# A change to a kernel

A Trainium2 kernel in raw Bass. Each change is traced through the code before it is run; then its result is given, and at the end why.

## The inputs

From the reference program:

~~~python
kernel_name = 'mk_audio_tower_d1_tok_audfeat256_r4_81ca60'
~~~

The reference program's inputs, by name, type and shape:

~~~text
x: float32 [16, 750, 64]
L0_tok_W_in: float32 [2, 64, 64]
L0_tok_b_in: float32 [2, 64]
L0_tok_W_out: float32 [2, 64, 64]
L0_tok_b_out: float32 [2, 64]
L0_tok_core_diag: float32 [64]
L0_tok_conv_filter: float32 [15]
L0_attn_ln_g: float32 [64]
L0_attn_ln_b: float32 [64]
L0_attn_fwd_w_ih: float32 [192, 64]
L0_attn_fwd_w_hh: float32 [192, 64]
L0_attn_fwd_b_ih: float32 [192]
L0_attn_fwd_b_hh: float32 [192]
L0_attn_rev_w_ih: float32 [192, 64]
L0_attn_rev_w_hh: float32 [192, 64]
L0_attn_rev_b_ih: float32 [192]
L0_attn_rev_b_hh: float32 [192]
L0_attn_gate_w: float32 [64, 128]
L0_attn_gate_b: float32 [64]
L0_attn_out_w: float32 [64, 64]
L0_attn_out_b: float32 [64]
L0_ffn_Wq_pk: float32 [64, 512]
L0_ffn_pk_keys: float32 [2, 64, 8, 32]
L0_ffn_Wq: float32 [64, 512]
L0_ffn_keys_table: float32 [32768, 64]
L0_ffn_values_table: float32 [32768, 64]
L0_ffn_Wo: float32 [512, 64]
~~~

## The kernel

This version passes the check below. Parts that the changes do not touch are left out, as marked.

~~~python
from contextlib import ExitStack
import numpy as np
import concourse.bass as bass
from concourse import mybir
ALU = mybir.AluOpType
ACT = mybir.ActivationFunctionType
AX_X = mybir.AxisListType.X
F32 = mybir.dt.float32
U32 = mybir.dt.uint32
B, T_IN, D = 16, 750, 64
TAPS, STRIDE = 15, 2
T = (T_IN - 1) // STRIDE + 1
PAD = TAPS // 2
PAIRS = B // 2
H, K, NK = 8, 16, 64
TT = 125
NT = T // TT
BLK = T_IN // TT
EPS = 1e-5
LOWEST = -3.0e38
HK = H * K
SEGMENTS = []
for _a in range(K):
    _nb = K // (_a + 1)
    if SEGMENTS and SEGMENTS[-1][2] == _nb:
        SEGMENTS[-1][1] += 1
    else:
        SEGMENTS.append([_a, 1, _nb])
CAND = sum(na * nb for _, na, nb in SEGMENTS)
GROUP = 5
NG = TT // GROUP
FIELDS = [
    ("ident", 128), ("mean", 128), ("vecs", 4 + 3 + TAPS + 3), ("gatew", 64), ("diff", 64),
    ("pickrev", 64), ("outw", 64), ("mask8", H), ("iota", CAND), ("causal", T + TT),
    ("headoff", H), ("wq", 512), ("wo", 512),
]
EARLY = [
    ("win0", 128), ("win1", 128), ("wout1", 128), ("wout0", 128), ("wih", 192), ("whh", 192),
    ("bih", 192), ("bhh", 192), ("dirsel", 2 * B), ("wqpkT", 256), ("keys", 1024),
]
WIDTH = sum(w for _, w in FIELDS)
EARLY_WIDTH = sum(w for _, w in EARLY)
V_BTOK, V_CORE, V_LNG, V_LNB, V_FILT = 0, 4, 5, 6, 7
V_GATEB = V_FILT + TAPS
V_OUTB = V_GATEB + 1
V_EPS = V_OUTB + 1
def fields(tensor, names):
    views, at = {}, 0
    for name, width in names:
        views[name] = tensor[:, at:at + width]
        at += width
    return views
def build(nc, x, pack, early, table, out):
    resid = nc.dram_tensor("resid", (B, D, T), F32).ap()
    with ExitStack() as ctx:
        cst = ctx.enter_context(nc.sbuf_tensor("cst", [128, WIDTH], F32))
        hist = ctx.enter_context(nc.sbuf_tensor("hist", [128, T, B], F32))
        keymat = ctx.enter_context(nc.sbuf_tensor("keymat", [64, 1024], F32))
        ps = ctx.enter_context(nc.psum_tensor("ps", [128, 8, 512], F32))
        col = fields(cst, FIELDS)
        with ExitStack() as until_gru:
            def sb(name, shape):
                return until_gru.enter_context(nc.sbuf_tensor(name, shape, F32))
# ... lines 64 to 72 left out
def token_mixer(nc, x, packs, csts, col, core, steps, resid, ps):
    vec = col["vecs"]
    with ExitStack() as ctx:
        def sb(name, shape):
            return ctx.enter_context(nc.sbuf_tensor(name, shape, F32))
        def sem(name):
            return ctx.enter_context(nc.semaphore(name))
# ... lines 80 to 114 left out
        def _(sp):
            for dst, src in zip(csts, packs):
                sp.dma_start(dst[:], src[:]).then_inc(s_cst, 16)
            with sp.Fori(0, PAIRS // 2) as g:
                for u in range(2):
                    sp.wait_ge(s_tr, g * 2 + (u + 1))
                    for half in range(2):
                        src = x[bass.ds(g * 2 + (u + 8 * half), 1)].rearrange("o (p k) d -> p (o k) d", k=BLK)
                        sp.dma_start(xin[u][:, :, half, :], src).then_inc(s_x[u], 16)
        @block.tensor
        def _(pe):
            pe.wait_ge(s_cst, 32)
            nc.tensor.nop().then_inc(s_tr, 2)
            banks = [ps[:, 4 * u:4 * u + 4, :] for u in range(2)]
            def layer(g, u, k, weight, src):
                for j in range(2):
                    mm = nc.tensor.matmul(banks[u][:, 2 + j, 0:T], weight, src[:, j * T:(j + 1) * T],
                                          start=True, stop=True)
                mm.then_inc(s_mm, 1)
            def stat(u, bank, src):
                nc.tensor.matmul(banks[u][:, bank, 0:T], col["mean"], src[:, :],
                                 start=True, stop=True).then_inc(s_stat, 1)
            with pe.Fori(0, PAIRS // 2) as g:
                for u in range(2):
                    pe.wait_ge(s_x[u], g * 32 + 32)
                    pe.wait_ge(s_xn, g * 2 + (u + 1))
                    for k in range(BLK):
                        tr = nc.tensor.transpose(banks[u][:, k // 3, (k % 3) * TT:(k % 3 + 1) * TT],
                                                 xin[u][:, k].rearrange("p a d -> p (a d)"), col["ident"][0:TT, 0:TT])
                    tr.then_inc(s_tr, 1)
                for u in range(2):
                    pe.wait_ge(s_xT, g * 2 + (u + 1))
                    layer(g, u, 0, col["win0"], xT[u])
                for u in range(2):
                    pe.wait_ge(s_th, g * 8 + (u + 1))
                    layer(g, u, 1, col["win1"], one[u])
                for u in range(2):
                    pe.wait_ge(s_sq, g * 2 + (u + 1))
                    layer(g, u, 2, col["wout1"], one[u])
                for u in range(2):
                    pe.wait_ge(s_th, g * 8 + (4 + u + 1))
                    layer(g, u, 3, col["wout0"], two[u])
                for u in range(2):
                    pe.wait_ge(s_nrm, g * 6 + (u + 1))
                    stat(u, 0, hT[u])
                for u in range(2):
                    pe.wait_ge(s_csq, g * 4 + (u + 1))
                    stat(u, 1, sq[u])
                for u in range(2):
                    pe.wait_ge(s_nrm, g * 6 + (2 + u + 1))
                    stat(u, 0, nrm[u])
                for u in range(2):
                    pe.wait_ge(s_csq, g * 4 + (2 + u + 1))
                    stat(u, 1, sq[u])
        @block.scalar
        def _(act):
            act.wait_ge(s_cst, 32)
            nc.scalar.activation(core[:], vec[:, V_CORE:V_CORE + 1], ACT.Abs).then_inc(s_setup, 1)
            act.wait_ge(s_pad, 4)
            with act.Fori(0, PAIRS // 2) as g:
                def tanh(g, u, k, dst):
                    act.wait_ge(s_mm, g * 8 + (2 * k + u + 1))
                    src = ps[:, 4 * u + 2:4 * u + 4, 0:T]
                    nc.scalar.activation(dst.rearrange("p (a b) -> p a b", a=2), src, ACT.Tanh,
                                         bias=vec[:, V_BTOK + k:V_BTOK + k + 1]).then_inc(s_th, 1)
                for u in range(2):
                    tanh(g, u, 0, one[u][:, :])
                for u in range(2):
                    tanh(g, u, 1, two[u][:, :])
                for u in range(2):
                    tanh(g, u, 2, two[u][:, :])
                for u in range(2):
                    act.wait_ge(s_cen, g * 4 + (u + 1))
                    tanh(g, u, 3, padded[u][:, PAD:PAD + T_IN])
                for v in range(2):
                    for u in range(2):
                        act.wait_ge(s_cen, g * 4 + (2 + 2 * v + u + 1))
                        nc.scalar.activation(sq[u][:, :], cen[u][:, :], ACT.Square).then_inc(s_csq, 1)
                    for u in range(2):
                        act.wait_ge(s_stat, g * 8 + (4 * v + 2 + u + 1))
                        nc.scalar.activation(sd[u][:, :], ps[:, 4 * u + 1, 0:T], ACT.Sqrt,
                                             bias=vec[:, V_EPS:V_EPS + 1]).then_inc(s_sd, 1)
                for u in range(2):
                    act.wait_ge(s_xn, g * 2 + (2 + u + 1))
                    nc.scalar.copy(steps[0:64, :, bass.ds(g * 2 + u, 1)], xn[u][0:64, :].unsqueeze(2))
                    nc.scalar.copy(steps[64:128, :, bass.ds(g * 2 + (u + B), 1)], xn[u][0:64, ::-1].unsqueeze(2))
                    nc.scalar.copy(steps[0:64, :, bass.ds(g * 2 + (u + 8), 1)], xn[u][64:128, :].unsqueeze(2)).then_inc(s_put, 1)
        @block.gpsimd
        def _(pool):
            for u in range(2):
                nc.gpsimd.memset(padded[u][:, 0:PAD], 0.0).then_inc(s_pad, 1)
                nc.gpsimd.memset(padded[u][:, PAD + T_IN:], 0.0).then_inc(s_pad, 1)
            with pool.Fori(0, PAIRS // 2) as g:
                for u in range(2):
                    pool.wait_ge(s_xn, g * 2 + (2 + u + 1))
                    nc.gpsimd.tensor_copy(steps[64:128, :, bass.ds(g * 2 + (u + 8 + B), 1)], xn[u][64:128, ::-1].unsqueeze(2)).then_inc(s_put2, 1)
                    for half in range(2):
                        pool.dma_start(resid[bass.ds(g * 2 + (u + 8 * half), 1)].rearrange("o d t -> (o d) t"),
                                       res[u][64 * half:64 * half + 64, :]).then_inc(s_res[u], 16)
                for u in range(2):
                    pool.wait_ge(s_res[u], g * 32 + 32)
                    pool.sem_inc(s_free, 1)
        @block.vector
        def _(dve):
# ... lines 219 to 221 left out
            dve.wait_ge(s_setup, 1)
            nc.vector.nop().then_inc(s_xn, 2)
            nc.vector.nop().then_inc(s_cen, 2)
            nc.vector.nop().then_inc(s_put, 2)
            nc.vector.nop().then_inc(s_put2, 2)
            nc.vector.nop().then_inc(s_free, 2)
            dve.wait_ge(s_pad, 4)
            with dve.Fori(0, PAIRS // 2) as g:
# ... lines 230 to 236 left out
                for u in range(2):
                    dve.wait_ge(s_th, g * 8 + (2 + u + 1))
                    nc.vector.scalar_tensor_tensor(one[u][:, :], two[u][:, :], core[:], two[u][:, :],
                                                   ALU.mult, ALU.mult).then_inc(s_sq, 1)
                for k in range(TAPS):
                    for u in range(2):
# ... lines 243 to 245 left out
                        if k == 0:
                            dve.wait_ge(s_th, g * 8 + (6 + u + 1))
                            nc.vector.tensor_scalar(hT[u][:, :], taps, f, None, ALU.mult).then_inc(done, 1)
                        else:
                            dve.wait_ge(s_dve, g * (2 * TAPS) + (2 * (k - 1) + u + 1))
                            nc.vector.scalar_tensor_tensor(hT[u][:, :], taps, f, hT[u][:, :],
                                                           ALU.mult, ALU.add).then_inc(done, 1)
                for v in range(2):
                    for u in range(2):
# ... lines 255 to 261 left out
                    for u in range(2):
# ... lines 263 to 267 left out
                        nc.vector.tensor_tensor((nrm, xn)[v][u][:, :], cen[u][:, :], sd[u][:, :],
                                                ALU.mult).then_inc(s_nrm, 1)
                    if v == 0:
                        for u in range(2):
# ... lines 272 to 274 left out
                for u in range(2):
                    dve.wait_ge(s_nrm, g * 6 + (4 + u + 1))
                    dve.wait_ge(s_dve, g * (2 * TAPS) + (2 * TAPS - 2 + u + 1))
                    nc.vector.tensor_scalar(xn[u][:, :], xn[u][:, :], vec[:, V_LNG:V_LNG + 1], vec[:, V_LNB:V_LNB + 1],
                                            ALU.mult, ALU.add).then_inc(s_xn, 1)
UNROLL = 22
def gru(nc, col, steps, states, ps):
    N = 2 * B
    with ExitStack() as ctx:
        def sb(name, shape):
            return ctx.enter_context(nc.sbuf_tensor(name, shape, F32))
        def sem(name):
            return ctx.enter_context(nc.semaphore(name))
# ... lines 288 to 303 left out
        part = [ctx.enter_context(nc.sbuf_tensor(f"bias_part{i}", [128, 4, 64], BF16)) for i in range(3)]
        bias = ctx.enter_context(nc.sbuf_tensor("bias", [128, 4, 64], BF16))
        which = ctx.enter_context(nc.sbuf_tensor("which", [128, N], BF16))
        s_b = sem("g_bias_chain")
        BIAS_LINKS = 11
# ... lines 309 to 312 left out
        assert rounds * UNROLL == T - 1 and UNROLL % 2 == 0
        def run(eng, step):
            step(0, 0, True)
            with eng.Fori(0, rounds) as i:
                for j in range(UNROLL):
                    step(i * UNROLL + (j + 1), (j + 1) % 2, False)
        @block.tensor
        def _(pe):
            def step(s, k, first):
                xs = steps[:, bass.ds(s, 1), :].rearrange("p o b -> p (o b)")
                bank = [ps[0:64, 4 * k + q, 0:N] for q in range(4)]
                def add_bias(q):
                    return nc.tensor.matmul(bank[(0, 1, 3, 2)[q]], bias[:, q, :], which[:], start=True,
                                            stop=(first and q == 3))
                def add_input(q, gate, stop):
                    return nc.tensor.matmul(bank[q], wih[gate], xs, start=False, stop=stop)
                add_bias(2)
                add_input(3, 2, True)
                add_bias(0)
                mr = add_input(0, 0, first)
                mn = add_bias(3)
                add_bias(1)
                mz = add_input(1, 1, first)
                if first:
                    mr.then_inc(s_r, 1)
                    mn.then_inc(s_n, 1)
                    mz.then_inc(s_z, 1)
                    return
                pe.wait_ge(s_h, s * 2)
                nc.tensor.matmul(bank[0], whh[0], hmov[:, 1 - k, :], start=False, stop=True).then_inc(s_r, 1)
                nc.tensor.matmul(bank[2], whh[2], hmov[:, 1 - k, :], start=False, stop=True).then_inc(s_n, 1)
                nc.tensor.matmul(bank[1], whh[1], hmov[:, 1 - k, :], start=False, stop=True).then_inc(s_z, 1)
            pe.wait_ge(s_b, BIAS_LINKS)
            run(pe, step)
        @block.scalar
        def _(act):
            def step(s, k, first):
                act.wait_ge(s_r, s + 1)
                nc.scalar.activation(r[:, k, :], ps[0:64, 4 * k, 0:N], ACT.Sigmoid).then_inc(s_rs, 1)
                act.wait_ge(s_z, s + 1)
                nc.scalar.activation(z[:, k, :], ps[0:64, 4 * k + 1, 0:N], ACT.Sigmoid).then_inc(s_zs, 1)
                act.wait_ge(s_pre, s + 1)
                nc.scalar.activation(n[:, k, :], npre[:, k, :], ACT.Tanh).then_inc(s_ns, 1)
            run(act, step)
        @block.vector
        def _(dve):
            count = [0]
            def link(ins):
                count[0] += 1
                ins.then_inc(s_b, 1)
                dve.wait_ge(s_b, count[0])
            bih, bhh = (col[w].rearrange("p (g d) -> p g d", g=3) for w in ("bih", "bhh"))
            nc.vector.tensor_tensor(total[:, 0:2, :], bih[:, 0:2, :], bhh[:, 0:2, :], ALU.add)
            nc.vector.tensor_copy(total[:, 2, :], bih[:, 2, :])
            link(nc.vector.tensor_copy(total[:, 3, :], bhh[:, 2, :]))
            link(nc.vector.tensor_copy(part[0][:], total[:]))
            link(nc.vector.tensor_tensor(left[:], total[:], part[0][:], ALU.subtract))
            link(nc.vector.tensor_copy(part[1][:], left[:]))
            link(nc.vector.tensor_tensor(left[:], left[:], part[1][:], ALU.subtract))
            link(nc.vector.tensor_copy(part[2][:], left[:]))
            link(nc.vector.memset(bias[:], 0.0))
            for i in range(3):
                link(nc.vector.tensor_copy(bias[32 * i:32 * i + 32], part[i][32 * i:32 * i + 32]))
            nc.vector.memset(hmov[:], 0.0)
            link(nc.vector.tensor_copy(which[:], col["dirsel"]))
            assert count[0] == BIAS_LINKS
            def step(s, k, first):
                dve.wait_ge(s_rs, s + 1)
                dve.wait_ge(s_n, s + 1)
                nc.vector.tensor_tensor(rn[:, k, :], ps[0:64, 4 * k + 2, 0:N], r[:, k, :], ALU.mult).then_inc(s_rn, 1)
                dve.wait_ge(s_rn, s + 1)
                nc.vector.tensor_tensor(npre[:, k, :], rn[:, k, :], ps[0:64, 4 * k + 3, 0:N], ALU.add).then_inc(s_pre, 1)
                dve.wait_ge(s_zs, s + 1)
                nc.vector.tensor_scalar(omz[:, k, :], z[:, k, :], -1.0, 1.0, ALU.mult, ALU.add).then_inc(s_omz, 1)
                if first:
                    nc.vector.memset(zh[:, k, :], 0.0).then_inc(s_zh, 1)
                else:
                    dve.wait_ge(s_st, s)
                    nc.vector.tensor_tensor(zh[:, k, :], z[:, k, :], states[:, bass.ds(s - 1, 1), :].rearrange("p o b -> p (o b)"),
                                            ALU.mult).then_inc(s_zh, 1)
                dve.wait_ge(s_omz, s + 1)
                dve.wait_ge(s_ns, s + 1)
                nc.vector.tensor_tensor(m[:, k, :], omz[:, k, :], n[:, k, :], ALU.mult).then_inc(s_m, 1)
                dve.wait_ge(s_zh, s + 1)
                dve.wait_ge(s_m, s + 1)
                nc.vector.tensor_tensor(hmov[0:64, k, 0:B], m[:, k, 0:B], zh[:, k, 0:B], ALU.add).then_inc(s_h, 1)
                nc.vector.tensor_tensor(hmov[64:128, k, B:], m[:, k, B:], zh[:, k, B:], ALU.add).then_inc(s_h, 1)
                nc.vector.tensor_tensor(states[:, bass.ds(s, 1), :].rearrange("p o b -> p (o b)"), m[:, k, :], zh[:, k, :],
                                        ALU.add).then_inc(s_st, 1)
            run(dve, step)
def turn_and_fold(nc, col, states, hist, keymat, ps):
    with nc.semaphore("b_key_product") as s_mm, nc.semaphore("b_copied") as s_cp, nc.Block() as block:
        @block.tensor
        def _(pe):
            for k in range(4):
                last = nc.tensor.matmul(ps[0:64, k, 0:256], col["wqpkT"][:, k * 64:(k + 1) * 64],
                                        col["keys"][:, k * 256:(k + 1) * 256], start=True, stop=True)
            last.then_inc(s_mm, 1)
        @block.scalar
        def _(act):
            nc.scalar.copy(hist[0:64], states[:, :, 0:B]).then_inc(s_cp, 1)
            act.wait_ge(s_mm, 1)
            nc.scalar.copy(keymat[:].rearrange("p (k n) -> p k n", k=4), ps[0:64, 0:4, 0:256]).then_inc(s_cp, 1)
            act.wait_ge(s_cp, 3)
        @block.vector
        def _(dve):
            nc.vector.tensor_copy(hist[64:128], states[:, ::-1, B:]).then_inc(s_cp, 1)
            dve.wait_ge(s_cp, 3)
def attention(nc, cst, keymat, table, out, resid, hist, ps):
    vec = cst["vecs"]
    ident = cst["ident"]
    with ExitStack() as ctx:
        def sb(name, shape, dt=F32):
            return ctx.enter_context(nc.sbuf_tensor(name, shape, dt))
        def sem(name):
            return ctx.enter_context(nc.semaphore(name))
        rows = sb("rows", [128, TT, 2 * D])
        wmat = sb("wmat", [128, TT, H])
        wT = sb("wT", [128, NT, TT])
        idxT = sb("idxT", [128, NT, TT], U32)
        kvT = sb("kvT", [128, H, T])
        vout = sb("vout", [TT, NT, H * D])
        resb = sb("resb", [64, T])
        gate = sb("gate", [64, T])
        mix = sb("mix", [64, T])
        cen = sb("cen", [64, T])
# ... lines 439 to 441 left out
        top = sb("top", [TT, 16, K])
        topi = sb("topi", [TT, 16, K], U32)
        topf = sb("topf", [TT, 16, K])
        cs = sb("cs", [TT, H, CAND])
        ci = sb("ci", [TT, H, CAND])
        fin = sb("fin", [TT, H, K])
# ... lines 448 to 450 left out
        idxf = sb("idxf", [TT, H, K])
        ew = sb("ew", [TT, H, K])
        esum = sb("esum", [TT, H])
# ... lines 454 to 464 left out
        s_chain = sem("c_pre_vector_chain")
        s_cur = sem("c_row_promoted")
        s_fs, s_fsc, s_fk = sem("c_score_product"), sem("c_scores_copied"), sem("c_scores_used")
        s_fd = sem("c_front_vector_chain")
        s_hot = sem("c_one_hot_chain")
        s_few, s_fexp = sem("c_exponents_ready"), sem("c_exponentials")
        s_fi, s_ft, s_fT = sem("c_indices_and_weights"), sem("c_turned"), sem("c_turned_copied")
        s_g = [sem(f"c_gathered{g}") for g in range(NG)]
        s_wm, s_rf, s_ke = sem("c_weight_matrix"), sem("c_row_slots_used"), sem("c_kv_copied")
        s_av, s_avc, s_aq, s_aqc = sem("c_vout_product"), sem("c_vout_copied"), sem("c_q_product"), sem("c_q_copied")
        s_s, s_sm, s_nm, s_e = sem("c_sim"), sem("c_sim_masked"), sem("c_max_negated"), sem("c_exp")
        s_ri, s_dg, s_tp, s_tpc = sem("c_sum_inverted"), sem("c_scaled_identity"), sem("c_probs_turned"), sem("c_probs_copied")
        s_o, s_osb, s_out = sem("c_out_summed"), sem("c_out_copied"), sem("c_out_stored")
        block = ctx.enter_context(nc.Block())
        def nothing(*_):
            pass
        def run(eng, pre, front, turn, weigh, promote, gathered, attend):
            pre(0)
            for c in range(NT):
                front(c, 0, c)
                if c < NT - 1:
                    turn(c, c)
                if c == 0:
                    weigh(0, 0)
            with eng.Fori(0, B - 1) as n:
                promote(n)
                for c in range(NT):
                    gathered(n * NT + c, c)
                    turn(n * NT + (c + NT - 1), (c + NT - 1) % NT)
                    weigh(n * NT + (c + 1), (c + 1) % NT)
                    attend(n * NT + c, n, c, n * NT + (c + NT))
                    if c == 0:
                        pre(n + 1)
                    front(n * NT + (c + NT), n + 1, c)
            promote(B - 1)
            for c in range(NT):
                gathered((B - 1) * NT + c, c)
                if c == 0:
                    turn(B * NT - 1, NT - 1)
                if c < NT - 1:
                    weigh((B - 1) * NT + c + 1, c + 1)
                attend((B - 1) * NT + c, B - 1, c, B * NT)
        def settle(eng):
            eng.sem_inc(s_passed, 1)
        @block.sync
        def _(sp):
            sp.dma_start(resb[:], resid[0]).then_inc(s_rb, 16)
            def stores(n):
                for c in range(NT):
                    sp.wait_ge(s_osb, n * NT + (c + 2))
                    dst = out[bass.ds(n, 1), c * TT:(c + 1) * TT, :] if not isinstance(n, int) else out[n:n + 1, c * TT:(c + 1) * TT, :]
                    sp.dma_start(dst.rearrange("o t d -> (o t) d"), osb[:]).then_inc(s_out, 16)
            with sp.Fori(0, B - 1) as n:
                sp.wait_ge(s_ph, n + 1)
                sp.dma_start(resb[:], resid[bass.ds(n + 1, 1)].rearrange("o d t -> (o d) t")).then_inc(s_rb, 16)
                stores(n)
            stores(B - 1)
            sp.wait_ge(s_out, 16 * (B * NT + 1))
        @block.gpsimd
        def _(pool):
            with pool.Fori(0, B) as n:
                for c in range(NT):
                    pool.wait_ge(s_fT, n * NT + (c + 1))
                    for g in range(NG):
                        pool.wait_ge(s_rf, n * (NT * NG) + (c * NG + g + 1))
                        settle(pool)
                        for t in range(g * GROUP, (g + 1) * GROUP):
                            nc.gpsimd.indirect_dma_start(
                                out=rows[:, t, :], out_offset=None, in_=table[:, :],
                                in_offset=bass.IndirectOffsetOnAxis(ap=idxT[:, c, t:t + 1], axis=0),
                            ).then_inc(s_g[g], 16)
        @block.tensor
        def _(pe):
            def mm(out_, lhsT, rhs, start=True, stop=True):
                return nc.tensor.matmul(out_, lhsT, rhs, start=start, stop=stop)
            nc.tensor.nop().then_inc(s_rf, NG)
            def pre(b):
                hb = hist[:, :, bass.ds(b, 1)] if not isinstance(b, int) else hist[:, :, b:b + 1]
                hb = hb.rearrange("p t o -> p (t o)")
                mm(ps[0:64, 2, 0:T], cst["gatew"], hb)
                mm(ps[0:64, 3, 0:T], cst["diff"], hb)
                mm(ps[0:64, 4, 0:T], cst["pickrev"], hb).then_inc(s_p1, 1)
                pe.wait_ge(s_pt, b + 1)
                settle(pe)
                mm(ps[0:64, 5, 0:T], cst["outw"][0:64], mix[:]).then_inc(s_po, 1)
                pe.wait_ge(s_ph, b + 1)
                settle(pe)
                mm(ps[0:64, 2, 0:T], cst["mean"][0:64, 0:64], pre_h[:]).then_inc(s_pm, 1)
                pe.wait_ge(s_pq, b + 1)
                settle(pe)
                mm(ps[0:64, 3, 0:T], cst["mean"][0:64, 0:64], gate[:]).then_inc(s_pv, 1)
            def front(f, b, c):
                pe.wait_ge(s_pu, b + 1)
                if not (isinstance(f, int) and f == 0):
                    pe.wait_ge(s_fT, f)
                mm(ps[0:TT, 2, :], pre_u[:, c * TT:(c + 1) * TT], keymat[:, 0:512])
                mm(ps[0:TT, 3, :], pre_u[:, c * TT:(c + 1) * TT], keymat[:, 512:1024]).then_inc(s_fs, 1)
            def turn(f, c):
                pe.wait_ge(s_fi, f + 1)
                nc.tensor.transpose(ps[:, 2, 0:TT], idxf[:].rearrange("p h k -> p (h k)"), ident[0:TT, 0:TT])
                nc.tensor.transpose(ps[:, 2, 128:128 + TT], ew[:].rearrange("p h k -> p (h k)"),
                                    ident[0:TT, 0:TT]).then_inc(s_ft, 1)
            def gathered(q, c):
                pe.wait_ge(s_wm, q + 1)
                pe.wait_ge(s_ke, q + 1)
                for g in range(NG):
                    pe.wait_ge(s_g[g], (q + 1) * (16 * GROUP))
                    for t in range(g * GROUP, (g + 1) * GROUP):
                        last = mm(ps[:, t // 64, (t % 64) * H:(t % 64 + 1) * H], rows[:, t, :], wmat[:, t, :])
                    last.then_inc(s_rf, 1)
            def attend(q, n, c, turned):
                pe.wait_ge(s_ke, q + 2)
                for h in range(H):
                    last = mm(ps[0:TT, 6, h * D:(h + 1) * D], kvT[64:128, h, c * TT:(c + 1) * TT],
                              cst["wo"][64:128, h * D:(h + 1) * D])
                last.then_inc(s_av, 1)
                pe.wait_ge(s_cur, n + 1)
                pe.wait_ge(s_fT, turned)
                settle(pe)
                for h in range(H):
                    last = mm(ps[0:64, 2 + h // 4, (h % 4) * TT:(h % 4 + 1) * TT], cst["wq"][0:64, h * D:(h + 1) * D],
                              cur_u[:, c * TT:(c + 1) * TT])
                last.then_inc(s_aq, 1)
                pe.wait_ge(s_aqc, q + 1)
                def sim(h):
                    if h >= 2:
                        pe.wait_ge(s_sm, q * H + (h - 1))
                    mm(ps[0:TT, 4 + h % 2, 0:(c + 1) * TT], qt[:, h, :], kvT[0:64, h, 0:(c + 1) * TT]).then_inc(s_s, 1)
                sim(0)
                for h in range(H):
                    if h + 1 < H:
                        sim(h + 1)
                    pe.wait_ge(s_dg, q * H + (h + 1))
                    if h == 0:
                        pe.wait_ge(s_avc, q + 1)
                    for j in range(c + 1):
                        last = mm(ps[0:TT, 6, j * TT:(j + 1) * TT], prob[:, h % 2, j * TT:(j + 1) * TT], dg[:, h % 2, :])
                    last.then_inc(s_tp, 1)
                    pe.wait_ge(s_tpc, q * H + (h + 1))
                    if h == 0:
                        pe.wait_ge(s_osb, q + 1)
                    for j in range(c + 1):
                        mm(ps[0:TT, 7, 0:D], probT[:, j * TT:(j + 1) * TT], vout[:, j, h * D:(h + 1) * D],
                           start=(h == 0 and j == 0), stop=False)
                mm(ps[0:TT, 7, 0:D], cur_h[:, c * TT:(c + 1) * TT], ident[0:64, 0:D], start=False).then_inc(s_o, 1)
            run(pe, pre, front, turn, nothing, nothing, gathered, attend)
        @block.scalar
        def _(act):
            def pre(b):
                act.wait_ge(s_p1, b + 1)
                nc.scalar.activation(gate[:], ps[0:64, 2, 0:T], ACT.Sigmoid, bias=vec[0:64, V_GATEB:V_GATEB + 1]).then_inc(s_pg, 1)
                act.wait_ge(s_pc, b + 1)
                nc.scalar.activation(gate[:], cen[:], ACT.Square).then_inc(s_pq, 1)
                act.wait_ge(s_pv, b + 1)
                nc.scalar.activation(mix[:], ps[0:64, 3, 0:T], ACT.Sqrt, bias=vec[0:64, V_EPS:V_EPS + 1]).then_inc(s_psd, 1)
            def front(f, b, c):
                act.wait_ge(s_fs, f + 1)
                if not (isinstance(f, int) and f == 0):
                    act.wait_ge(s_fk, f)
                flat = sc[:].rearrange("p g k -> p (g k)")
                nc.scalar.copy(flat[:, 0:512], ps[0:TT, 2, :])
                nc.scalar.copy(flat[:, 512:1024], ps[0:TT, 3, :]).then_inc(s_fsc, 1)
                act.wait_ge(s_few, f + 1)
                nc.scalar.activation(ew[:], ew[:], ACT.Exp).then_inc(s_fexp, 1)
            def promote(n):
                act.wait_ge(s_pu, n + 1)
                act.wait_ge(s_o, n * NT + 1)
                nc.scalar.copy(cur_h[:], pre_h[:])
                nc.scalar.copy(cur_u[:], pre_u[:]).then_inc(s_cur, 1)
            def gathered(q, c):
                act.wait_ge(s_rf, q * NG + 2 * NG)
                dst = kvT[:, :, c * TT:(c + 1) * TT]
                nc.scalar.copy(dst[:, :, 0:64], ps[:, 0, :].rearrange("p (t h) -> p h t", h=H))
                nc.scalar.copy(dst[:, :, 64:TT], ps[:, 1, 0:(TT - 64) * H].rearrange("p (t h) -> p h t", h=H)).then_inc(s_ke, 1)
            def attend(q, n, c, turned):
                act.wait_ge(s_av, q + 1)
                nc.scalar.copy(vout[:, c, :], ps[0:TT, 6, :]).then_inc(s_avc, 1)
                act.wait_ge(s_aq, q + 1)
                for j in range(2):
                    last = nc.scalar.mul(qt[:, 4 * j:4 * j + 4, :], ps[0:64, 2 + j, 0:4 * TT].rearrange("p (h t) -> p h t", h=4), D ** -0.5)
                last.then_inc(s_aqc, 1)
                J = (c + 1) * TT
                for h in range(H):
                    act.wait_ge(s_nm, q * H + (h + 1))
                    if h >= 2:
                        act.wait_ge(s_tp, q * H + (h - 1))
                    nc.scalar.activation(prob[:, h % 2, 0:J], sm[:, h % 2, 0:J], ACT.Exp, bias=mx[:, 1, h:h + 1],
                                         accum_out=mx[:, 2, h:h + 1]).then_inc(s_e, 1)
                    act.wait_ge(s_tp, q * H + (h + 1))
                    nc.scalar.copy(probT[:, 0:J], ps[0:TT, 6, 0:J]).then_inc(s_tpc, 1)
                act.wait_ge(s_o, q + 2)
                act.wait_ge(s_out, q * 16 + 16)
                nc.scalar.copy(osb[:], ps[0:TT, 7, 0:D]).then_inc(s_osb, 1)
            run(act, pre, front, nothing, nothing, promote, gathered, attend)
        @block.vector
        def _(dve):
            nc.vector.nop().then_inc(s_ke, 1)
            nc.vector.nop().then_inc(s_osb, 1)
            nc.vector.nop().then_inc(s_o, 1)
            nc.vector.nop().then_inc(s_out, 16)
            def pre(b):
                dve.wait_ge(s_pg, b + 1)
                nc.vector.tensor_tensor(mix[:], gate[:], ps[0:64, 3, 0:T], ALU.mult).then_inc(s_chain, 1)
                dve.wait_ge(s_chain, b * 3 + 1)
                nc.vector.tensor_tensor(mix[:], mix[:], ps[0:64, 4, 0:T], ALU.add).then_inc(s_pt, 1)
                dve.wait_ge(s_po, b + 1)
                dve.wait_ge(s_rb, b * 16 + 16)
                if not (isinstance(b, int) and b == 0):
                    dve.wait_ge(s_cur, b)
                nc.vector.scalar_tensor_tensor(pre_h[:], ps[0:64, 5, 0:T], vec[0:64, V_OUTB:V_OUTB + 1], resb[:],
                                               ALU.add, ALU.add).then_inc(s_ph, 1)
                dve.wait_ge(s_ph, b + 1)
                dve.wait_ge(s_pm, b + 1)
                nc.vector.tensor_tensor(cen[:], pre_h[:], ps[0:64, 2, 0:T], ALU.subtract).then_inc(s_pc, 1)
                dve.wait_ge(s_psd, b + 1)
                nc.vector.reciprocal(mix[:], mix[:]).then_inc(s_chain, 1)
                dve.wait_ge(s_pc, b + 1)
                dve.wait_ge(s_chain, b * 3 + 2)
                nc.vector.tensor_tensor(pre_u[:], cen[:], mix[:], ALU.mult).then_inc(s_pu, 1)
                nc.vector.nop().then_inc(s_chain, 1)
            LINKS = 18
            def front(f, b, c):
                count = [0]
                def link(ins):
                    count[0] += 1
                    ins.then_inc(s_fd, 1)
                    dve.wait_ge(s_fd, f * LINKS + count[0])
                def top16(values, best, where, groups):
                    settle(dve)
                    for g in range(groups):
                        last = nc.vector.max(best[:, g, 0:8], values[:, g, :])
                    link(last)
                    settle(dve)
                    for g in range(groups):
# ... lines 699 to 709 left out
                    return last
                dve.wait_ge(s_fsc, f + 1)
                top16(sc, top, topi, 16).then_inc(s_fk, 1)
                dve.wait_ge(s_fk, f + 1)
# ... lines 714 to 733 left out
                link(top16(cs, fin, posi, H))
                nc.vector.tensor_tensor(ew[:], fin[:], fin[:, :, 0:1].broadcast_to([TT, H, K]), ALU.subtract).then_inc(s_few, 1)
                link(nc.vector.tensor_copy(posf[:], posi[:]))
                for h in range(0, H, 2):
                    nc.vector.tensor_tensor(hot[:], posf[:, h:h + 2, :].unsqueeze(3).broadcast_to([TT, 2, K, CAND]),
                                            cst["iota"][0:TT].unsqueeze(1).unsqueeze(1).broadcast_to([TT, 2, K, CAND]),
                                            ALU.is_equal).then_inc(s_hot, 1)
                    dve.wait_ge(s_hot, f * 12 + (3 * (h // 2) + 1))
                    nc.vector.tensor_tensor(hot[:], hot[:], ci[:, h:h + 2, :].unsqueeze(2).broadcast_to([TT, 2, K, CAND]),
                                            ALU.mult).then_inc(s_hot, 1)
                    dve.wait_ge(s_hot, f * 12 + (3 * (h // 2) + 2))
                    nc.vector.tensor_reduce(idxf[:, h:h + 2, :], hot[:], AX_X, ALU.add).then_inc(s_hot, 1)
                    dve.wait_ge(s_hot, f * 12 + (3 * (h // 2) + 3))
                dve.wait_ge(s_fexp, f + 1)
                link(nc.vector.tensor_reduce(esum[:], ew[:], AX_X, ALU.add))
                link(nc.vector.reciprocal(esum[:], esum[:]))
                nc.vector.tensor_tensor(ew[:], ew[:], esum[:].unsqueeze(2).broadcast_to([TT, H, K]), ALU.mult).then_inc(s_fi, 1)
                while count[0] < LINKS:
                    count[0] += 1
                    nc.vector.nop().then_inc(s_fd, 1)
            def turn(f, c):
                dve.wait_ge(s_ft, f + 1)
                if not (isinstance(f, int) and f < NT):
                    dve.wait_ge(s_rf, f * NG - (NT - 2) * NG)
                nc.vector.tensor_copy(idxT[:, c, :], ps[:, 2, 0:TT])
                nc.vector.tensor_copy(wT[:, c, :], ps[:, 2, 128:128 + TT]).then_inc(s_fT, 1)
            def weigh(q, c):
                dve.wait_ge(s_rf, q * NG + NG)
                dve.wait_ge(s_fT, q + 1)
                nc.vector.tensor_tensor(wmat[:], wT[:, c, :].unsqueeze(2).broadcast_to([128, TT, H]),
                                        cst["mask8"].unsqueeze(1).broadcast_to([128, TT, H]), ALU.mult).then_inc(s_wm, 1)
            def attend(q, n, c, turned):
                J = (c + 1) * TT
                mask = cst["causal"][0:TT, T - c * TT:T + TT]
                def scaled_identity(h):
                    dve.wait_ge(s_e, q * H + (h + 1))
                    nc.vector.reciprocal(mx[:, 3, h:h + 1], mx[:, 2, h:h + 1]).then_inc(s_ri, 1)
                    dve.wait_ge(s_ri, q * H + (h + 1))
                    if h >= 2:
                        dve.wait_ge(s_tp, q * H + (h - 1))
                    nc.vector.tensor_scalar(dg[:, h % 2, :], ident[0:TT, 0:TT], mx[:, 3, h:h + 1], None,
                                            ALU.mult).then_inc(s_dg, 1)
                for h in range(H):
                    dve.wait_ge(s_s, q * H + (h + 1))
                    if h >= 2:
                        dve.wait_ge(s_e, q * H + (h - 1))
                    settle(dve)
                    nc.vector.tensor_tensor_reduce(sm[:, h % 2, 0:J], ps[0:TT, 4 + h % 2, 0:J], mask, 1.0, LOWEST,
                                                   ALU.add, ALU.max, mx[:, 0, h:h + 1]).then_inc(s_sm, 1)
                    dve.wait_ge(s_sm, q * H + (h + 1))
                    nc.vector.tensor_scalar(mx[:, 1, h:h + 1], mx[:, 0, h:h + 1], -1.0, None, ALU.mult).then_inc(s_nm, 1)
                    if h >= 1:
                        scaled_identity(h - 1)
                scaled_identity(H - 1)
            run(dve, pre, front, turn, weigh, nothing, nothing, attend)
def kernel(**inputs):
    from concourse.bacc import Bacc
    from concourse.bass_utils import run_bass_kernel_spmd
    pack, early = pack_constants(inputs)
    table = np.concatenate([inputs["L0_ffn_keys_table"], inputs["L0_ffn_values_table"]], axis=1)
    arrays = {"x_dram": np.ascontiguousarray(inputs["x"]), "pack_dram": pack, "early_dram": early,
              "table_dram": np.ascontiguousarray(table)}
    nc = Bacc("TRN2", target_bir_lowering=False, num_devices=1)
    args = [nc.dram_tensor(name, a.shape, mybir.dt.from_np(a.dtype), kind="ExternalInput").ap()
            for name, a in arrays.items()]
    result = nc.dram_tensor("out_dram", (B, T, D), F32, kind="ExternalOutput").ap()
    build(nc, *args, result)
    r = run_bass_kernel_spmd(nc, [arrays], core_ids=[0])
    return r.results[0]["out_dram"]
def pack_constants(inputs):
    w = {k[3:]: np.asarray(v) for k, v in inputs.items() if k != "x"}
    def two(a, b):
        z = np.zeros((128, 128), np.float32)
        z[0:64, 0:64], z[64:, 64:] = a, b
        return z
    def low(a):
        z = np.zeros((128, a.shape[1]), np.float32)
        z[0:a.shape[0]] = a
        return z
    def both(v):
        return np.concatenate([v, v])[:, None]
# ... lines 815 to 830 left out
    for side in ("ih", "hh"):
        f["w" + side] = np.concatenate([w[f"attn_fwd_w_{side}"].T, w[f"attn_rev_w_{side}"].T])
        rows = np.zeros((128, 192), np.float32)
        for i in (0, 32, 64):
            rows[i], rows[i + 1] = w[f"attn_fwd_b_{side}"], w[f"attn_rev_b_{side}"]
        f["b" + side] = rows
    f["gatew"] = w["attn_gate_w"].T
    eye = np.eye(64, dtype=np.float32)
    f["diff"] = np.concatenate([eye, -eye])
    f["pickrev"] = np.concatenate([0 * eye, eye])
    f["outw"] = low(w["attn_out_w"].T)
    f["mask8"] = np.repeat(np.eye(H, dtype=np.float32), K, axis=0)
    f["iota"] = np.broadcast_to(np.arange(CAND, dtype=np.float32), (128, CAND))
    tri = np.where(np.arange(128)[:, None] >= np.arange(TT)[None], 0.0, LOWEST).astype(np.float32)
    f["causal"] = np.concatenate([np.zeros((128, T), np.float32), tri], axis=1)
    f["headoff"] = np.broadcast_to(np.arange(H, dtype=np.float32) * NK * NK, (128, H))
    qpk = w["ffn_Wq_pk"].T.reshape(4, 128, 64)
    f["wqpkT"] = np.concatenate(list(qpk), axis=1)
    keys = np.zeros((2, 2, 4, 32, 4, 64), np.float32)
    for h in range(4):
        keys[:, :, h, :, h, :] = w["ffn_pk_keys"].reshape(2, 64, 2, 4, 32)[:, :, :, h].transpose(0, 2, 3, 1)
    f["keys"] = np.concatenate(list(keys.reshape(4, 128, 256)), axis=1)
    f["wq"] = low(w["ffn_Wq"])
    wo = np.zeros((128, 512), np.float32)
    wo[64:] = w["ffn_Wo"].reshape(8, 64, 64).transpose(1, 0, 2).reshape(64, 512)
    f["wo"] = wo
# ... lines 857 to 860 left out
~~~

## The check

Each version is built for the chip and then run in the instruction-level simulator with its race detector on. The run must end, and the outputs must be finite and agree with the reference within bounds. A version can fail by a data race, a semaphore race, a deadlock, NaN or inf, wrong values, a read of memory that it has not written, or a refusal by the build. The simulator fills memory that was never written with NaN and refuses most reads of bytes that still belong to an earlier tile.

## Change 1, to the kernel above

~~~diff
--- before.py
+++ after.py
@@ -27,8 +27,6 @@
     else:
         SEGMENTS.append([_a, 1, _nb])
 CAND = sum(na * nb for _, na, nb in SEGMENTS)
-GROUP = 5
-NG = TT // GROUP
 FIELDS = [
     ("ident", 128), ("mean", 128), ("vecs", 4 + 3 + TAPS + 3), ("gatew", 64), ("diff", 64),
     ("pickrev", 64), ("outw", 64), ("mask8", H), ("iota", CAND), ("causal", T + TT),
@@ -426,10 +424,9 @@
             return ctx.enter_context(nc.sbuf_tensor(name, shape, dt))
         def sem(name):
             return ctx.enter_context(nc.semaphore(name))
-        rows = sb("rows", [128, TT, 2 * D])
-        wmat = sb("wmat", [128, TT, H])
-        wT = sb("wT", [128, NT, TT])
-        idxT = sb("idxT", [128, NT, TT], U32)
+        rows = sb("rows", [TT, HK, 2 * D])
+        wtok = sb("wtok", [TT, NT, HK])
+        idx = sb("idx", [TT, NT, HK], U32)
         kvT = sb("kvT", [128, H, T])
         vout = sb("vout", [TT, NT, H * D])
         resb = sb("resb", [64, T])
@@ -468,9 +465,9 @@
         s_fd = sem("c_front_vector_chain")
         s_hot = sem("c_one_hot_chain")
         s_few, s_fexp = sem("c_exponents_ready"), sem("c_exponentials")
-        s_fi, s_ft, s_fT = sem("c_indices_and_weights"), sem("c_turned"), sem("c_turned_copied")
-        s_g = [sem(f"c_gathered{g}") for g in range(NG)]
-        s_wm, s_rf, s_ke = sem("c_weight_matrix"), sem("c_row_slots_used"), sem("c_kv_copied")
+        s_fi = sem("c_indices_and_weights")
+        s_g = [sem(f"c_gathered{h}") for h in range(H)]
+        s_wm, s_rf, s_ke = sem("c_rows_weighted"), sem("c_row_slots_used"), sem("c_kv_copied")
         s_av, s_avc, s_aq, s_aqc = sem("c_vout_product"), sem("c_vout_copied"), sem("c_q_product"), sem("c_q_copied")
         s_s, s_sm, s_nm, s_e = sem("c_sim"), sem("c_sim_masked"), sem("c_max_negated"), sem("c_exp")
         s_ri, s_dg, s_tp, s_tpc = sem("c_sum_inverted"), sem("c_scaled_identity"), sem("c_probs_turned"), sem("c_probs_copied")
@@ -478,32 +475,22 @@
         block = ctx.enter_context(nc.Block())
         def nothing(*_):
             pass
-        def run(eng, pre, front, turn, weigh, promote, gathered, attend):
+        def run(eng, pre, front, promote, gathered, attend):
             pre(0)
             for c in range(NT):
                 front(c, 0, c)
-                if c < NT - 1:
-                    turn(c, c)
-                if c == 0:
-                    weigh(0, 0)
             with eng.Fori(0, B - 1) as n:
                 promote(n)
                 for c in range(NT):
                     gathered(n * NT + c, c)
-                    turn(n * NT + (c + NT - 1), (c + NT - 1) % NT)
-                    weigh(n * NT + (c + 1), (c + 1) % NT)
-                    attend(n * NT + c, n, c, n * NT + (c + NT))
+                    attend(n * NT + c, n, c)
                     if c == 0:
                         pre(n + 1)
                     front(n * NT + (c + NT), n + 1, c)
             promote(B - 1)
             for c in range(NT):
                 gathered((B - 1) * NT + c, c)
-                if c == 0:
-                    turn(B * NT - 1, NT - 1)
-                if c < NT - 1:
-                    weigh((B - 1) * NT + c + 1, c + 1)
-                attend((B - 1) * NT + c, B - 1, c, B * NT)
+                attend((B - 1) * NT + c, B - 1, c)
         def settle(eng):
             eng.sem_inc(s_passed, 1)
         @block.sync
@@ -524,20 +511,20 @@
         def _(pool):
             with pool.Fori(0, B) as n:
                 for c in range(NT):
-                    pool.wait_ge(s_fT, n * NT + (c + 1))
-                    for g in range(NG):
-                        pool.wait_ge(s_rf, n * (NT * NG) + (c * NG + g + 1))
+                    pool.wait_ge(s_fi, n * NT + (c + 1))
+                    for h in range(H):
+                        pool.wait_ge(s_rf, n * (NT * H) + (c * H + h + 1))
                         settle(pool)
-                        for t in range(g * GROUP, (g + 1) * GROUP):
+                        for k in range(h * K, (h + 1) * K):
                             nc.gpsimd.indirect_dma_start(
-                                out=rows[:, t, :], out_offset=None, in_=table[:, :],
-                                in_offset=bass.IndirectOffsetOnAxis(ap=idxT[:, c, t:t + 1], axis=0),
-                            ).then_inc(s_g[g], 16)
+                                out=rows[:, k, :], out_offset=None, in_=table[:, :],
+                                in_offset=bass.IndirectOffsetOnAxis(ap=idx[:, c, k:k + 1], axis=0),
+                            ).then_inc(s_g[h], 16)
         @block.tensor
         def _(pe):
             def mm(out_, lhsT, rhs, start=True, stop=True):
                 return nc.tensor.matmul(out_, lhsT, rhs, start=start, stop=stop)
-            nc.tensor.nop().then_inc(s_rf, NG)
+            nc.tensor.nop().then_inc(s_rf, H)
             def pre(b):
                 hb = hist[:, :, bass.ds(b, 1)] if not isinstance(b, int) else hist[:, :, b:b + 1]
                 hb = hb.rearrange("p t o -> p (t o)")
@@ -556,30 +543,25 @@
             def front(f, b, c):
                 pe.wait_ge(s_pu, b + 1)
                 if not (isinstance(f, int) and f == 0):
-                    pe.wait_ge(s_fT, f)
+                    pe.wait_ge(s_fsc, f)
                 mm(ps[0:TT, 2, :], pre_u[:, c * TT:(c + 1) * TT], keymat[:, 0:512])
                 mm(ps[0:TT, 3, :], pre_u[:, c * TT:(c + 1) * TT], keymat[:, 512:1024]).then_inc(s_fs, 1)
-            def turn(f, c):
-                pe.wait_ge(s_fi, f + 1)
-                nc.tensor.transpose(ps[:, 2, 0:TT], idxf[:].rearrange("p h k -> p (h k)"), ident[0:TT, 0:TT])
-                nc.tensor.transpose(ps[:, 2, 128:128 + TT], ew[:].rearrange("p h k -> p (h k)"),
-                                    ident[0:TT, 0:TT]).then_inc(s_ft, 1)
             def gathered(q, c):
-                pe.wait_ge(s_wm, q + 1)
                 pe.wait_ge(s_ke, q + 1)
-                for g in range(NG):
-                    pe.wait_ge(s_g[g], (q + 1) * (16 * GROUP))
-                    for t in range(g * GROUP, (g + 1) * GROUP):
-                        last = mm(ps[:, t // 64, (t % 64) * H:(t % 64 + 1) * H], rows[:, t, :], wmat[:, t, :])
+                for h in range(H):
+                    pe.wait_ge(s_wm, q * H + (h + 1))
+                    for k in range(K):
+                        last = mm(ps[:, h // 4, (h % 4) * TT:(h % 4 + 1) * TT], rows[:, h * K + k, :],
+                                  ident[0:TT, 0:TT], start=(k == 0), stop=(k == K - 1))
                     last.then_inc(s_rf, 1)
-            def attend(q, n, c, turned):
+            def attend(q, n, c):
                 pe.wait_ge(s_ke, q + 2)
                 for h in range(H):
                     last = mm(ps[0:TT, 6, h * D:(h + 1) * D], kvT[64:128, h, c * TT:(c + 1) * TT],
                               cst["wo"][64:128, h * D:(h + 1) * D])
                 last.then_inc(s_av, 1)
                 pe.wait_ge(s_cur, n + 1)
-                pe.wait_ge(s_fT, turned)
+                pe.wait_ge(s_fsc, q + NT)
                 settle(pe)
                 for h in range(H):
                     last = mm(ps[0:64, 2 + h // 4, (h % 4) * TT:(h % 4 + 1) * TT], cst["wq"][0:64, h * D:(h + 1) * D],
@@ -607,7 +589,7 @@
                         mm(ps[0:TT, 7, 0:D], probT[:, j * TT:(j + 1) * TT], vout[:, j, h * D:(h + 1) * D],
                            start=(h == 0 and j == 0), stop=False)
                 mm(ps[0:TT, 7, 0:D], cur_h[:, c * TT:(c + 1) * TT], ident[0:64, 0:D], start=False).then_inc(s_o, 1)
-            run(pe, pre, front, turn, nothing, nothing, gathered, attend)
+            run(pe, pre, front, nothing, gathered, attend)
         @block.scalar
         def _(act):
             def pre(b):
@@ -632,11 +614,11 @@
                 nc.scalar.copy(cur_h[:], pre_h[:])
                 nc.scalar.copy(cur_u[:], pre_u[:]).then_inc(s_cur, 1)
             def gathered(q, c):
-                act.wait_ge(s_rf, q * NG + 2 * NG)
+                act.wait_ge(s_rf, q * H + 2 * H)
                 dst = kvT[:, :, c * TT:(c + 1) * TT]
-                nc.scalar.copy(dst[:, :, 0:64], ps[:, 0, :].rearrange("p (t h) -> p h t", h=H))
-                nc.scalar.copy(dst[:, :, 64:TT], ps[:, 1, 0:(TT - 64) * H].rearrange("p (t h) -> p h t", h=H)).then_inc(s_ke, 1)
-            def attend(q, n, c, turned):
+                nc.scalar.copy(dst[:, 0:4, :], ps[:, 0, 0:4 * TT].rearrange("p (h t) -> p h t", h=4))
+                nc.scalar.copy(dst[:, 4:8, :], ps[:, 1, 0:4 * TT].rearrange("p (h t) -> p h t", h=4)).then_inc(s_ke, 1)
+            def attend(q, n, c):
                 act.wait_ge(s_av, q + 1)
                 nc.scalar.copy(vout[:, c, :], ps[0:TT, 6, :]).then_inc(s_avc, 1)
                 act.wait_ge(s_aq, q + 1)
@@ -655,7 +637,7 @@
                 act.wait_ge(s_o, q + 2)
                 act.wait_ge(s_out, q * 16 + 16)
                 nc.scalar.copy(osb[:], ps[0:TT, 7, 0:D]).then_inc(s_osb, 1)
-            run(act, pre, front, nothing, nothing, promote, gathered, attend)
+            run(act, pre, front, promote, gathered, attend)
         @block.vector
         def _(dve):
             nc.vector.nop().then_inc(s_ke, 1)
@@ -682,7 +664,7 @@
                 dve.wait_ge(s_chain, b * 3 + 2)
                 nc.vector.tensor_tensor(pre_u[:], cen[:], mix[:], ALU.mult).then_inc(s_pu, 1)
                 nc.vector.nop().then_inc(s_chain, 1)
-            LINKS = 18
+            LINKS = 19
             def front(f, b, c):
                 count = [0]
                 def link(ins):
@@ -744,25 +726,23 @@
                     dve.wait_ge(s_hot, f * 12 + (3 * (h // 2) + 2))
                     nc.vector.tensor_reduce(idxf[:, h:h + 2, :], hot[:], AX_X, ALU.add).then_inc(s_hot, 1)
                     dve.wait_ge(s_hot, f * 12 + (3 * (h // 2) + 3))
+                link(nc.vector.tensor_copy(idx[:, c, :], idxf[:].rearrange("p h k -> p (h k)")))
                 dve.wait_ge(s_fexp, f + 1)
                 link(nc.vector.tensor_reduce(esum[:], ew[:], AX_X, ALU.add))
                 link(nc.vector.reciprocal(esum[:], esum[:]))
-                nc.vector.tensor_tensor(ew[:], ew[:], esum[:].unsqueeze(2).broadcast_to([TT, H, K]), ALU.mult).then_inc(s_fi, 1)
+                nc.vector.tensor_tensor(wtok[:, c, :].rearrange("p (h k) -> p h k", k=K), ew[:],
+                                        esum[:].unsqueeze(2).broadcast_to([TT, H, K]), ALU.mult).then_inc(s_fi, 1)
                 while count[0] < LINKS:
                     count[0] += 1
                     nc.vector.nop().then_inc(s_fd, 1)
-            def turn(f, c):
-                dve.wait_ge(s_ft, f + 1)
-                if not (isinstance(f, int) and f < NT):
-                    dve.wait_ge(s_rf, f * NG - (NT - 2) * NG)
-                nc.vector.tensor_copy(idxT[:, c, :], ps[:, 2, 0:TT])
-                nc.vector.tensor_copy(wT[:, c, :], ps[:, 2, 128:128 + TT]).then_inc(s_fT, 1)
-            def weigh(q, c):
-                dve.wait_ge(s_rf, q * NG + NG)
-                dve.wait_ge(s_fT, q + 1)
-                nc.vector.tensor_tensor(wmat[:], wT[:, c, :].unsqueeze(2).broadcast_to([128, TT, H]),
-                                        cst["mask8"].unsqueeze(1).broadcast_to([128, TT, H]), ALU.mult).then_inc(s_wm, 1)
-            def attend(q, n, c, turned):
+            def gathered(q, c):
+                dve.wait_ge(s_fi, q + 1)
+                for h in range(H):
+                    dve.wait_ge(s_g[h], (q + 1) * (16 * K))
+                    group = rows[:, h * K:(h + 1) * K, :]
+                    nc.vector.tensor_tensor(group, group, wtok[:, c, h * K:(h + 1) * K].unsqueeze(2).broadcast_to([TT, K, 2 * D]),
+                                            ALU.mult).then_inc(s_wm, 1)
+            def attend(q, n, c):
                 J = (c + 1) * TT
                 mask = cst["causal"][0:TT, T - c * TT:T + TT]
                 def scaled_identity(h):
@@ -785,7 +765,7 @@
                     if h >= 1:
                         scaled_identity(h - 1)
                 scaled_identity(H - 1)
-            run(dve, pre, front, turn, weigh, nothing, nothing, attend)
+            run(dve, pre, front, nothing, gathered, attend)
 def kernel(**inputs):
     from concourse.bacc import Bacc
     from concourse.bass_utils import run_bass_kernel_spmd
~~~

### Trace

1. The hunks, in order.
- `GROUP` and `NG` are removed.
- Buffers: `rows` becomes `[TT, HK, 2*D]` = [125, 128, 128] fp32. `wmat`, `wT` and `idxT` go. `wtok` and `idx` ([125, 3, 128], U32 for `idx`) come in.
- Semaphores: `s_ft` and `s_fT` go; `s_g` has 8 entries in place of 25.
- `run` loses `turn` and `weigh`.
- Pool: waits on `s_fi`, loops over h, gathers 16 rows per head with `idx[:, c, k:k+1]`.
- PE: primes `s_rf` with 8; `front` waits `s_fsc >= f`; `turn` is removed; `gathered` accumulates 16 matmuls against `ident` per head into banks 0 and 1; `attend` waits `s_fsc >= q + NT`.
- ACT: `gathered` waits `s_rf >= q*8 + 16` and copies four heads per bank.
- DVE: `LINKS = 19`; `front` writes `idx` and `wtok`; a new `gathered` scales `rows` in place.

2. Constants and space. T = 749//2 + 1 = 375, NT = 3, HK = 128, q and f run 0..47. `rows` per partition: 125·128·4 = 64000 B before, 128·128·4 = 65536 B after. `wmat` (4000 B) goes; `wT` and `idxT` (1500 B each) become 1536 B each. The net change is −2392 B, so space does not refuse the build.

3. Shapes in PE `gathered`. lhsT `rows[:, h*K+k, :]` is [125, 128], rhs `ident[0:125, 0:125]`, output [128, 125] at columns (h%4)·125, ending at 500 ≤ 512. Both operands are fp32 SBUF starting at partition 0. The sum over k gives kv[d, t] per head, which ACT reads as "p (h t) -> p h t". Four groups share a bank. The Trainium skill, "PSUM — Partial Sum Buffer", warns that a second `first_mm` clears the bits of an open group, and states that only bits, not data, are cleared. Here head h ends with k = 15 before head h+1 starts, so no group is open and the finished sums stay readable.

4. `s_rf`. Primed to 8, plus 1 per head. Pool at tile q, head h waits 8q + h + 1, which is the matmul group of head h at tile q−1: q = 1, h = 0 needs 9; q = 47, h = 7 needs 384 = 8 + 46·8 + 8. That group read the same 16 slots, after DVE's scaling through `s_wm`. ACT waits 8q + 16, all heads of tile q; at q = 47 that is 392 = 8 + 48·8. PE's rewrite of banks 0 and 1 is held by `pe.wait_ge(s_ke, q + 1)`. The counts agree.

5. `s_g[h]` and `s_wm`. Each tile adds 16·16 = 256 to `s_g[h]`; DVE waits (q+1)·256, the full count. The next tile's gathers on that semaphore need `s_rf`, which follows `s_wm`, which follows that wait, so no other increments can meet it. PE waits `s_wm >= 8q + h + 1`, matching one increment per head.

6. First reads. `idx[:, c, :]` is written by a linked copy in DVE `front(f)`, before the instruction carrying `s_fi`; Pool waits `s_fi >= q + 1`. `wtok` is written by that instruction and DVE waits `s_fi >= q + 1`. Overwrite of slot c by `front(q+3)`: DVE has passed all eight `s_g` waits of tile q, and its `attend(q)` waited on `s_s`, which follows PE's `s_wm` waits. Both reuses are ordered. One link is added and `LINKS` rises by one; the links in `top16` are partly left out.

7. Waits lost with `turn`. PE lost `s_fi >= f+1`; DVE lost `s_ft >= f+1` and an `s_rf` wait. `s_fT >= f` in PE `front` became `s_fsc >= f`. For banks 2 and 3 this suffices: `s_fsc = f` marks ACT's copies of `front(f−1)`. In `attend`, `s_fsc >= q + 3` marks the copies of `front(q+2)`, the last front before it; at q = 45..47 it asks 48, 49, 50.

8. Those last counts. ACT increments `s_fsc` once per front: f = 0, 1, 2 in the prologue, then f = n·3 + c + 3 up to n = 14, c = 2, f = 47. The total is 48. The old code passed the constant `turned = B * NT` = 48 in the epilogue. The new line `pe.wait_ge(s_fsc, q + NT)` gives 48 at q = 45, which is met, and 49 at q = 46, which no instruction ever provides. If the run gets that far, PE stops there for ever; ACT then stops at `s_aq >= 47` and SP at `s_osb`. This hang lies in the epilogue, so any earlier fault comes first.

9. The buffer `ew` in the prologue, fronts 0, 1, 2 back to back. The last DVE compute instruction of `front(0)` now reads `ew` and `esum` and increments `s_fi`. The next writes to `ew` are DVE's subtract in `front(1)` and ACT's Exp after `s_few >= 2`. The old chain was `s_fi` → PE turn → `s_ft` → DVE turn. Does anything still order them? The read carries `s_fi`, and DVE waits `s_fi >= 1` only in `gathered(0)`, after `front(2)`. Between them stand the links of `front(1)`: each waits on `s_fd` for the completion of a later DVE instruction. The Trainium skill, "PSUM — Partial Sum Buffer", states that VectorE's queue is strict FIFO; that gives start order. The read is many instructions older than the subtract, with completed links between, and "VectorE: DVE Perf Modes" reports that one intervening DVE op removed the stale same-engine read. Whether the detector credits a later instruction's completion to an earlier one, the Trainium skill does not say. A report here is possible, not certain.

10. The same gap touches Pool. `s_fi >= q+1` follows the linked `idx` copy, so that read is ordered by explicit semaphores. `idxf` is read by the linked copy before the next front writes it. `idxf` is complete at the copy through the last `s_hot` wait.

11. Deadlock in the steady loop. Order per engine: gathered(q), attend(q), pre, front(q+3). DVE `gathered(q)` needs Pool, which needs `s_fi >= q+1` (three fronts old) and PE `gathered(q−1)`. PE `attend(q)` needs ACT's copy in `front(q+2)`, which needs `s_fs` from PE's earlier front and `s_fk >= q+2` from DVE `front(q+1)`. ACT `front(q+2)` ends on `s_few`, which DVE gives before `gathered(q)`. At q = 0 the wait is 3, at q = 22 it is 25, at q = 44 it is 47: all reachable. No cycle appears before q = 46.

12. Bank 2 in `pre(n+1)`: PE writes banks 2 to 4 after `attend`, whose `s_aqc` wait covers ACT's reads; these lines are unchanged in order, and `front` waits `s_pu`.

13. Weighing. The shapes, accumulation groups and gather counts close. The unlinked read of `ew` in step 9 is a possible race report in the prologue, on one engine with completed links between. The wait for `s_fsc >= 49` at q = 46 fails on every schedule, since the count ends at 48. The forecast is a hang of PE in the second `attend` of the epilogue.

Verdict before the run: it deadlocks (chance of passing: 2 in 100).

### Result

The version deadlocked.

~~~text
DeadlockException: Deadlock detected!
simulate(): machine quiescent with 13 timeline(s) still parked — deadlock:
  The program has branches, so an instruction said to be still to come may never run.
  Core 0: PE is stuck at I-4465 (EventSemaphore, just before kernel.py:526): c_scores_copied (Sem155) is 48 and must be >= 49. Everything found on this core that adds to it has run; ACT I-5071 (TensorCopy, kernel.py:608) is the last in program order.
  Core 0: ACT is stuck at I-5135 (Activation, kernel.py:626): c_q_product (Sem175) is 46 and must be >= 47. PE I-4473 (Matmult, kernel.py:526) would add 1, but comes 8 instructions after I-4465, where PE is stuck; 1 more instruction would add to it.
  Core 0: PL is stuck at I-7331 (EventSemaphore): barrier_Pool_Activation_PE_DVE_SP_gather (Sem96) is 0 and must be >= 4. SP I-7328 (Drain, just after kernel.py:503) would add 1, but comes 3 instructions after I-2036, where SP is stuck; 3 more instructions would add 
~~~

## Trying a fix

Step 8 found it: PE's line shows `c_scores_copied` at 48 against 49, the `s_fsc` wait at q = 46; ACT's 46 against 47 follows. The Pool line is cut. Capping the epilogue's wait at `B * NT` suffices; no other printed wait exceeds its total.

~~~diff
--- before.py
+++ after.py
@@ -562,5 +562,5 @@
                 last.then_inc(s_av, 1)
                 pe.wait_ge(s_cur, n + 1)
-                pe.wait_ge(s_fsc, q + NT)
+                pe.wait_ge(s_fsc, B * NT if isinstance(q, int) else q + NT)
                 settle(pe)
                 for h in range(H):
~~~

In the epilogue q is a plain integer, so the wait asks 48, the total that ACT supplies; in the loop q + 3 still covers the copies of the last front. Banks 2 and 3 have no later front to guard. The remaining risks are a race report hidden by the hang, in code after the stuck wait, and wrong values. The reuse of `ew` in step 9 ran before the hang without a report, and the layouts agree, so a pass is likely. Chance of passing: 91 in 100.

The patched version passed the check.

The run confirms that the hang is gone and that the values and both race checks hold in the simulator; the patched version was not run on a chip. The patch cures the fault: 48 marks the last copy of scores out of banks 2 and 3, and in the loop the wait is unchanged. It gives up no overlap and no part of the change. The change leaves `mask8` packed in `FIELDS` with no printed reader, so it could go too if no left-out line reads it.

## Why change 1 failed

A wait target may not exceed the total of its increments; the rule follows from `wait_ge` itself, since no instruction is left to raise the count. The kernel kept it by passing `turned`, which was `n * NT + (c + NT)` in the loop and the constant `B * NT` in the epilogue; the change dropped that argument. A chip would hang too (not run), since the missing increment exists in no instruction stream.

The trace in hindsight. Step 8 decided it, and the run bears it out. The doubt of step 9, DVE's unlinked read of `ew` before the next subtract, is settled for the checker: the patched version keeps those lines and passed; that says nothing about the chip. Step 6 rested on left-out lines for the link count under `LINKS = 19`; the patched version keeps that count and those links, so the count holds for the checker.

To carry over. When a change replaces a wait target that the caller passed in with a formula such as `q + NT`, evaluate it at the epilogue's trips and compare it with the total number of increments, since the producer stage stops before the consumer does.
